# A change to a kernel

A Trainium2 kernel in raw Bass. Each change is traced through the code before it is run; then its result is given, and at the end why.

## The inputs

The reference program's inputs, by name, type and shape:

~~~text
x: float32 [64, 64, 512]
itok_B_0_7: int32 [64]
itok_B_0_6: int32 [64]
L0_cond_weights: float32 [8, 64, 64]
L0_ffn_w_gate_up: float32 [4096, 512]
L0_ffn_w_proj: float32 [512, 2048]
L1_cond_W: float32 [512, 512]
L1_cond_A: float32 [8, 16, 512]
L1_cond_Bm: float32 [8, 512, 16]
L1_cond_scalings: float32 [8]
L1_ffn_router_w: float32 [4096, 512]
L1_ffn_router_b: float32 [4096]
L1_ffn_expert_w: float32 [8, 512, 512]
L1_ffn_expert_b: float32 [8, 512]
~~~

## The kernel

This version passes the check below. Parts that the changes do not touch are left out, as marked.

~~~python
from contextlib import ExitStack
import concourse.bass as bass
from concourse import mybir
F32 = mybir.dt.float32
F32R = mybir.dt.float32r
BF16 = mybir.dt.bfloat16
I32 = mybir.dt.int32
U16 = mybir.dt.uint16
ALU = mybir.AluOpType
ACT = mybir.ActivationFunctionType
AX = mybir.AxisListType
P = 128
D = 512
DC = D // P
# ... lines 15 to 17 left out
BLK = 512
SUB = BLK // P
NBLK = T // BLK
SPB = BLK // C
HID = 4 * D
HC = HID // P
# ... lines 24 to 38 left out
FRONT_AT = {11: ("xa",), 12: ("h0",), 14: ("h1",)}
# ... lines 40 to 44 left out
PAIRS = HC // 2
def quant_of(h):
    return [3 * h + 3, 3 * h + 4, 3 * h + 5] if h < PAIRS - 1 else []
for _h in range(PAIRS):
    _j = 2 * _h
    FIRST.append(f"gu{_j}@0")
    GU_ORDER.append((0, _j))
    if _h:
        FIRST.append(f"gu{_j - 2}@1")
        GU_ORDER.append((1, _j - 2))
    FIRST += [f"q{k}" for k in quant_of(_h)[:2]]
    FIRST.append(f"gu{_j + 1}@0")
    GU_ORDER.append((0, _j + 1))
    if _h:
        FIRST.append(f"gu{_j - 1}@1")
        GU_ORDER.append((1, _j - 1))
    else:
        FIRST += ["mix0@1", "mix1@1"]
    FIRST += [f"q{k}" for k in quant_of(_h)[2:]]
SECOND = ["ss"] + [f"gu{_j}" for _j in range(HC - AHEAD, HC)] + ["t0", "t1", "xa", "h0", "h1"]
GU_ORDER += [(1, _j) for _j in range(HC - AHEAD, HC)]
REST = ["mix0", "mix1", "ss"]
# ... lines 67 to 74 stand in the diff
    if p == HC - 1:
        return (HC - 1) % RING
    return KEPT[p % len(KEPT)] % RING
def second_ring(p):
    return 1 if p == HC - 1 else p % 4
def second_freed(p):
    if p < 2:
        return HC - 1 + p
    return HC + (HC - 2 if p == HC - 1 else p - 3)
def use(i, name):
    if isinstance(i, int):
        if i < 2 and f"{name}@{i}" in FIRST:
            n = FIRST.index(f"{name}@{i}")
        elif i == 0:
            n = FIRST.index(name)
        elif i == 1:
            n = len(FIRST) + SECOND.index(name)
        elif i == NBLK or (i == NBLK - 1 and name == "h1"):
            n = len(FIRST) + len(SECOND) + (NBLK - 3) * len(REST) + len(LAST) + TAIL.index(name if i == NBLK else "last h1")
        elif i == NBLK - 1:
            n = len(FIRST) + len(SECOND) + (NBLK - 3) * len(REST) + LAST.index(name)
        else:
            n = len(FIRST) + len(SECOND) + (i - 2) * len(REST) + REST.index(name)
        return n, n
    base = len(FIRST) + len(SECOND) - 2 * len(REST) + REST.index(name)
    return i * len(REST) + base, base
# ... lines 101 to 104 left out
assert len(REST) % 2 == 0 and len(FIRST) % 2 == 0 and len(SECOND) % 2 == 0
def build(nc, x, idx7, idx6, cond_w, w_ffn, WcT, AT, Bt, scal, rwT, rb, ewT, eb, out):
# ... lines 107 to 112 left out
    with root:
        def sb(name, shape, dt, ctx=root):
            return ctx.enter_context(nc.sbuf_tensor(name, shape, dt))
        def pb(name, shape, ctx=root, dt=F32):
            return ctx.enter_context(nc.psum_tensor(name, shape, dt))
        def sem(name):
            return root.enter_context(nc.semaphore(name))
        ident = sb("ident", [P, P], F32)
        pa = ExitStack()
# ... lines 122 to 125 left out
        x_mix = sb("x_mix", [P, SUB, D], F32, pa)
# ... lines 127 to 130 left out
        mixw = sb("mixw", [P, SUB, P], F32, pa)
        mixw1 = sb("mixw1", [P, SUB, P], F32, pa)
# ... lines 133 to 138 left out
        py = ExitStack()
# ... lines 140 to 152 left out
        x_res = sb("x_res", [P, SUB, D], F32, pa)
        sq = sb("sq", [P, BLK], F32, pa)
        sumsq = sb("sumsq", [P, BLK], F32, pa)
        ones_col = sb("ones_col", [P, 1], F32, pa)
        var = sb("var", [P, SUB], F32, pa)
        inv = sb("inv", [P, SUB], F32, pa)
        minus_half = sb("minus_half", [P, SUB], F32, pa)
        subject_i = sb("subject_i", [1, NB_SAMPLES], I32, pa)
        idx_i = sb("idx_i", [P, NB_SAMPLES], I32, pa)
        adapter_i = sb("adapter_i", [P, 1], I32, pa)
        adapter_f = sb("adapter_f", [P, 1], F32, pa)
        scal_sb = sb("scal_sb", [P, 1], F32, pa)
        lmask = sb("lmask", [P, NB_SAMPLES], F32, pa)
        pq = ExitStack()
        q_raw = sb("q_raw", [P, 3, UW], F32, pq)
        q_mag = sb("q_mag", [P, 3, UW], BF16, pq)
        q_sign = sb("q_sign", [P, 3, UW], BF16, pq)
        q_scale = sb("q_scale", [P, UW], BF16, pq)
        q_gap = sb("q_gap", [P, UW], BF16, pq)
        q_res = sb("q_res", [P, 2, UW], BF16, pq)
        pq.close()
        x1t_hi = sb("x1t_hi", [P, DC, BLK], F32R, pa)
        x1t_lo = sb("x1t_lo", [P, DC, BLK], F32R, pa)
        xa = sb("xa", [P, BLK], F32, pa)
        xa_hi = sb("xa_hi", [P, BLK], F32R, pa)
# ... lines 178 to 184 stand in the diff
        rraw = sb("rraw", [P, E, DC, D], F32, raw_stack)
        raw_stack.close()
        rw_lo = sb("rw_lo", [P, E, DC, D], F32R, pbc)
        rw_hi = sb("rw_hi", [P, E, DC, D], F32R, pbc)
        hb = sb("hb", [P, 2, DC, 2, P], F32R, pbc)
        p2 = ExitStack()
        HO = D // 2
        p4 = ExitStack()
        eb_sb = sb("eb_sb", [P, E, D], F32, p4)
        p4.close()
        bias_sb = sb("bias_sb", [P, 2, E, HO], F32, p2)
        wts = sb("wts", [P, 2, 2, D], F32, p2)
        step_col = sb("step_col", [P, 4], F32, p2)
        lead_in = sb("lead_in", [P, 2, D], F32, p2)
        code_in = sb("code_in", [P, 2, 2, D], BF16, p2)
        half_in = sb("half_in", [P, 2, 4, HO], U16, p2)
        digits = sb("digits", [P, 2, D], F32, p2)
        c_ring = sb("c_ring", [P, 4, E], F32, p2)
        L = sb("L", [P, 2, E, HO], F32, p2)
        p3 = ExitStack()
        acc = sb("acc", [P, 2, D], F32, p3)
        xin = sb("xin", [P, 2, D], F32, p3)
# ... lines 207 to 216 left out
        spare = [pb(f"spare{s}", [P, 2, HO], p2) for s in range(4)]
        plane = [pb(f"plane{s}", [P, 2, HO], p2) for s in range(4)]
        p2.close()
        p3 = ExitStack()
        ex = [pb(f"ex{s}", [P, D], p3) for s in range(E)]
# ... lines 222 to 237 left out
        subject_in = sem("subject_in")
        xmix_in = sem("xmix_in")
        mixw_in = sem("mixw_in")
        mixw0_in = sem("mixw0_in")
        xres_in = sem("xres_in")
        xmix1_in = sem("xmix1_in")
        mixw1_in = sem("mixw1_in")
        hid1_out = [sem(f"hid1_out{s}") for s in range(RING)]
        hid1_in = [sem(f"hid1_in{s}") for s in range(RING)]
        qraw_in = [sem(f"qraw_in{b}") for b in range(3)]
        filled = sem("filled")
        drained = sem("drained")
        act_half = sem("act_half")
        gate_ready = sem("gate_ready")
        hi_ready = sem("hi_ready")
        sq_ready = sem("sq_ready")
        lo_ready = sem("lo_ready")
        ss_ready = sem("ss_ready")
        proj_done = sem("proj_done")
        inv_ready = sem("inv_ready")
        x1_ready = sem("x1_ready")
        x1_stored = sem("x1_stored")
# ... lines 260 to 265 stand in the diff
        q_in = sem("q_in")
        q_step = sem("q_step")
        table_in = sem("table_in")
        mean_ready = sem("mean_ready")
        q_done = sem("q_done")
        w_done = sem("w_done")
        rraw_in = [sem(f"rraw_in{e}") for e in range(E)]
        rhi = sem("rhi")
        rlo = sem("rlo")
        braw_in = sem("braw_in")
        b_const = sem("b_const")
        seeded = sem("seeded")
        hb_in = [sem("hb_in0"), sem("hb_in1")]
        plane_filled = sem("plane_filled")
        evac = sem("evac")
        tour = sem("tour")
        lead_ready = sem("lead_ready")
        lead_out = [sem("lead_out0"), sem("lead_out1")]
        half_out = [sem("half_out0"), sem("half_out1")]
        signs = sem("signs")
        placed = sem("placed")
        joined = sem("joined")
        half_in_done = sem("half_in_done")
        dec = sem("dec")
        decoded = sem("decoded")
        eraw_in = [sem(f"eraw_in{e}") for e in range(E)]
        ehi = sem("ehi")
        elo = sem("elo")
        eb_in = sem("eb_in")
        x1_in = [sem("x1_in0"), sem("x1_in1")]
        ex_filled = sem("ex_filled")
        w_ready = sem("w_ready")
        spill_in = [sem("spill_in0"), sem("spill_in1")]
        summed = sem("summed")
        bias_step = sem("bias_step")
        ex_seeded = sem("ex_seeded")
        exp_step = sem("exp_step")
        out_done = [sem("out_done0"), sem("out_done1")]
        block = root.enter_context(nc.Block())
        A_USES = len(FIRST) + len(SECOND) + (NBLK - 2) * len(REST) + len(TAIL)
        def l1_use(l, name):
            return use(l + 1, name)
        def act_halves(i, k):
            if isinstance(i, int) and i == 0:
                return k
            return 2 + (i - 1) * 6 + k
        def l1_halves(l, k):
            if isinstance(l, int) and l == NBLK - 1:
                return 2 + (NBLK - 1) * 6 + k
            return act_halves(l + 1, 2 + k)
        XB = x.rearrange("(i s p) t -> i p s t", s=SUB, p=P)
        X1B = x1_dram.rearrange("(i s p) t -> i p s t", s=SUB, p=P)
        X1L = x1_dram.rearrange("(i b p) (c a j) -> i a p c b j", p=TOK, b=BLK // TOK, a=P // TOK, j=TOK)
        HB = h_dram.rearrange("(i s) p c v k -> i c v p s k", s=SUB)
        HT = h_dram.rearrange("n p c v k -> n p (c v k)")
        OT = out.rearrange("(n p) d -> n p d", p=P)
        X1T = x1_dram.rearrange("(n p) d -> n p d", p=P)
        def split_slot(i, j):
            if isinstance(i, int) and i == 1:
                r = second_ring(j)
                hi, lo = (hid_hi, hid_lo) if r < 2 else (y_hi, y_lo)
                return hi[:, r % 2, :], lo[:, r % 2, :]
            return hid_hi[:, j % 2, :], hid_lo[:, j % 2, :]
        def one(ap, i):
            if isinstance(i, int):
                return ap[i]
            names = " ".join("abcdef"[:len(ap.shape) - 1])
            return ap[bass.ds(i, 1)].rearrange(f"z {names} -> (z a) {names[2:]}"
                                               .replace("(z a)", "(z a)"))
        @block.sync
        def _(sp):
            def gather_mix(i, w, done, samples=range(SPB)):
                for q in samples:
                    v = sp.value_load(subject_i[0:1, bass.ds(i * SPB + q, 1)], min_val=0, max_val=E - 1)
# ... lines 340 to 344 left out
            def keep_hid(j):
                sp.wait_ge(drained, use(1, f"gu{j}")[0] + 1)
# ... lines 347 to 360 left out
            sp.dma_start(x_res[:, :, :], one(XB, 1)).then_inc(xmix1_in, 16)
# ... lines 362 to 365 left out
            for k in range(5, NU):
# ... lines 367 to 372 left out
                if k == 9:
                    sp.wait_ge(drained, use(1, "mix1")[0] + 1)
                    sp.dma_start(x_mix[:, :, :], WcT.rearrange("(c p) n -> p c n", p=P)).then_inc(raw_small, 16)
                    sp.dma_start(x_res[:, :, :], one(XB, 0)).then_inc(xres_in, 16)
# ... lines 377 to 392 left out
            sp.wait_ge(drained, use(2, "mix1")[0] + 1)
            sp.dma_start(x_mix[:, :, :], one(XB, 3)).then_inc(xmix_in, 16)
            gather_mix(3, mixw, mixw_in)
            sp.wait_ge(lo_ready, 2 * HC)
            sp.wait_ge(ss_ready, 2 * HC)
            rows_for_turning(1)
            with sp.Fori(4, NBLK) as i:
                mixed = sp.snap(use(i - 1, "mix1")[0] + 1)
                sp.wait_ge(drained, mixed)
                sp.dma_start(x_mix[:, :, :], one(XB, i)).then_inc(xmix_in, 16)
                gather_mix(i, mixw, mixw_in)
                sp.wait_ge(x1t_ready, sp.snap(i * 2 - 6))
                rows_for_turning(i - 2)
            def send_h(l, u):
                sp.wait_ge(drained, l1_use(l, f"h{u}")[0] + 1)
                for b in range(2):
                    for v in range(2):
                        sp.dma_start(HB[l, 2 * u + b, v], ht[:, b, v, :].bitcast(F32).rearrange("p (s k) -> p s k", k=P))\
                            .then_inc(h_stored, 16)
            sp.wait_ge(drained, use(NBLK - 1, "mix1")[0] + 1)
            sp.wait_ge(x1t_ready, 2 * (NBLK - 3))
            rows_for_turning(NBLK - 2)
            sp.wait_ge(x1t_ready, 2 * (NBLK - 2))
            sp.dma_start(bias_sb[:, :, :, :], rb).then_inc(braw_in, 16)
# ... lines 417 to 426 stand in the diff
            send_h(NBLK - 1, 1)
            sp.wait_ge(h_stored, 128 * NBLK)
            def spill_lead(n, u):
                sp.dma_start(one(lead_dram, n), lead[:, u, :]).then_inc(lead_out[u], 16)
            def spill_half(n, s):
                sp.dma_start(one(code_dram, n)[:, s * (2 * D):(s + 1) * (2 * D)],
                             half_code[:, s, :, :].bitcast(BF16).rearrange("p q n -> p (q n)")).then_inc(half_out[s], 16)
            def load_lead(n, u):
                sp.dma_start(lead_in[:, u, :], one(lead_dram, n)).then_inc(spill_in[u], 16)
            def load_halves(n):
                sp.dma_start(half_in[:, :, :, :].bitcast(BF16).rearrange("p s q n -> p (s q n)"), one(code_dram, n)).then_inc(half_in_done, 16)
            def spill(n, u, first, both, second):
                sp.wait_ge(joined, first)
                spill_half(n, 0)
                sp.wait_ge(lead_ready, both)
                spill_lead(n, u)
                sp.wait_ge(joined, second)
                spill_half(n, 1)
            for u in range(2):
                sp.wait_ge(plane_filled, (u + 1) * PT)
                load_h(2 + u, u)
                spill(u, u, 2 * u + 1, 2 * u + 2, 2 * u + 2)
# ... lines 449 to 520 left out
        def _(pool):
# ... lines 522 to 528 left out
            nc.gpsimd.memset(ident[:, :], 0.0).then_inc(ident_ready, 1)
            pool.wait_ge(ident_ready, 1)
            nc.gpsimd.affine_select(out=ident[:, :], in_=ident[:, :], compare_op=ALU.not_equal, fill=1.0,
# ... lines 532 to 534 left out
            def power(i):
                pool.wait_ge(drained, use(i + 1, "ss")[0] + 1)
                if not (isinstance(i, int) and i == 0):
                    pool.wait_ge(x1_ready, i * SUB)
# ... lines 539 to 544 left out
        def _(act):
            def small_weights():
                act.wait_ge(raw_small, 32)
                nc.scalar.activation(a_hi[:, :, :], a_raw[:, :, :], ACT.Copy).then_inc(w_hi_ready, 1)
                nc.scalar.activation(b_hi[:, :], b_raw[:, :], ACT.Copy).then_inc(w_hi_ready, 1)
            def linear_weights():
                act.wait_ge(raw_small, 48)
                act.wait_ge(filled, use(1, f"gu{HC - 1}")[0] + 1)
                nc.scalar.activation(wc_hi[:, :, :], x_mix[:, :, :], ACT.Copy).then_inc(w_hi_ready, 1)
            def mix(i):
                y = y1_hi if isinstance(i, int) and i == 1 else y_hi
                for u in range(2):
                    n, s = use(i, f"mix{u}")
                    act.wait_ge(filled, n + 1)
                    nc.scalar.activation(y[:, 2 * u:2 * u + 2, :], slot[s % 2][:, :, :], ACT.Copy)\
                        .then_inc(act_half, 1)
# ... lines 561 to 566 left out
            def quant_mean(k):
# ... lines 568 to 570 left out
                nc.scalar.activation(q_scale[:, :], slot[s % 2][:, :, :].rearrange("p a n -> p (a n)"), ACT.Copy).then_inc(mean_ready, 1)
            def quant_out(k):
                act.wait_ge(q_done, k + 1)
                what, j = UNITS[k]
                if what == "up":
                    nc.scalar.activation(wgu[:, :, 2 * j * P:(2 * j + 2) * P],
                                         q_res[:, k % 2, :].rearrange("p (c k) -> p c k", c=DC), ACT.Copy).then_inc(w_done, 1)
                else:
                    nc.scalar.activation(wpj[:, 2 * j:2 * j + 2, :],
                                         q_res[:, k % 2, :].rearrange("p (c k) -> p c k", c=2), ACT.Copy).then_inc(w_done, 1)
            def silu(i, j):
                n, s = use(i, f"gu{j}")
                act.wait_ge(filled, n + 1)
                if isinstance(i, int) and i < 2:
                    k = gu_count(i, j)
                    if k >= 2:
                        act.wait_ge(drained, use(GU_ORDER[k - 2][0], f"gu{GU_ORDER[k - 2][1]}")[0] + 1)
                else:
                    k = j
                    act.wait_ge(drained, (use(i, f"gu{j - 2}")[0] if j >= 2 else use(i, "mix0")[0]) + 1)
                nc.scalar.activation(gate[:, k % 2, :], slot[s % 2][:, 0, :], ACT.Silu).then_inc(gate_ready, 1)
            def high(i, j, h):
# ... lines 593 to 597 left out
                elif not (first_block(i) and j < 2):
                    act.wait_ge(proj_done, i * HC + (j - 1))
                nc.scalar.activation(split_slot(i, j)[0], h, ACT.Copy).then_inc(hi_ready, 1)
# ... lines 601 to 610 left out
            def hidden(i, j, square=True):
                act.wait_ge(drained, use(i, f"gu{j}")[0] + 1)
# ... lines 613 to 615 left out
            def second_hidden(p):
                j = SECOND_ORDER[p]
                if j in KEPT or j == HC - 1:
                    act.wait_ge(drained, use(1, f"gu{j}")[0] + 1)
# ... lines 620 to 622 left out
            def turn(l, u):
                n, s = l1_use(l, f"t{u}")
                act.wait_ge(filled, n + 1)
                nc.scalar.activation(x1t_hi[:, 2 * u:2 * u + 2, :], slot[s % 2][:, :, :], ACT.Copy).then_inc(act_half, 1)
                if u == 1 and not (isinstance(l, int) and l == NBLK - 1):
                    act.wait_ge(x1_stored, (l + 1) * 16)
                    act.dma_start(x_res[:, :, :], one(XB, l + 1)).then_inc(xres_in, 16)
            def turned(l, u):
                act.wait_ge(cols_ready, 4 * (l - 1) + 2 * (u + 1))
                nc.scalar.activation(x1t_hi[:, 2 * u:2 * u + 2, :], cols[:, :, :], ACT.Copy).then_inc(act_half, 1)
            def next_rows(l):
                act.wait_ge(x1_stored, (l + 1) * 16)
                act.dma_start(x_res[:, :, :], one(XB, l + 1)).then_inc(xres_in, 16)
            def adapt(l):
                act.wait_ge(xa_masked, l + 1)
                nc.scalar.activation(xa_hi[:, :], xa[:, :], ACT.Copy).then_inc(xa_hi_ready, 1)
            def copy_h(l, u):
                n, s = l1_use(l, f"h{u}")
                act.wait_ge(filled, n + 1)
                if u == 1:
                    act.wait_ge(h_stored, l * 128 + 64)
                elif not (isinstance(l, int) and l == 0):
                    act.wait_ge(h_stored, l * 128)
                nc.scalar.activation(ht[:, :, 0, :], slot[s % 2][:, :, :], ACT.Copy).then_inc(act_half, 1)
            def send_h(l, u):
                n, s = l1_use(l, f"h{u}")
                act.wait_ge(drained, n + 1)
                for b in range(2):
                    for v in range(2):
                        dst = HB[l, 2 * u + b, v] if isinstance(l, int) else \
                            HB[bass.ds(l, 1), 2 * u + b, v].rearrange("z p s k -> (z p) s k")
                        act.dma_start(dst, ht[:, b, v, :].bitcast(F32).rearrange("p (s k) -> p s k", k=P))\
                            .then_inc(h_stored, 16)
            def store_h(l, u):
                copy_h(l, u)
                send_h(l, u)
            def store_x1(i):
                act.wait_ge(x1_ready, (i + 1) * SUB)
                act.dma_start(one(X1B, i), x_res[:, :, :]).then_inc(x1_stored, 16)
# ... lines 662 to 673 left out
            for h in range(PAIRS):
# ... lines 675 to 683 left out
                act.wait_ge(drained, use(0, f"gu{j}")[0] + 1)
# ... lines 685 to 692 left out
                act.wait_ge(drained, use(0, f"gu{j + 1}")[0] + 1)
# ... lines 694 to 707 left out
            small_weights()
            linear_weights()
            for p in range(4, HC):
                second_hidden(p)
                if p in (5, 6):
                    turn(0, p - 5)
                if p == 8:
                    adapt(0)
                if p == 10:
                    store_h(0, 0)
                if p == 13:
                    store_h(0, 1)
            def block(i):
                mix(i)
                for j in range(HC):
                    silu(i, j)
                    if j == 0:
                        store_x1(i - 1)
                    hidden(i, j)
                    if j == 2:
                        next_rows(i - 1)
                    if j in (9, 10):
# ... lines 730 to 737 stand in the diff
                block(i)
            block(NBLK - 1)
            def split_router(e):
                act.wait_ge(rraw_in[e], 16)
                nc.scalar.activation(rw_hi[:, e, :, :], rraw[:, e, :, :], ACT.Copy).then_inc(rhi, 1)
            def seed(s, b):
                nc.scalar.activation(plane[b][:, :, :], bias_sb[:, s, 2 * b:2 * b + 2, :], ACT.Copy).then_inc(seeded, 1)
            act.wait_ge(proj_done, NBLK * HC)
            split_router(0)
            split_router(1)
            copy_h(NBLK - 2, 1)
            act.wait_ge(x1_ready, NBLK * SUB)
# ... lines 750 to 756 stand in the diff
            for b in range(1, 4):
                seed(0, b)
            split_router(3)
            split_router(4)
            copy_h(NBLK - 1, 0)
            split_router(5)
            split_router(6)
            split_router(7)
            copy_h(NBLK - 1, 1)
            def evacuate(n, s):
                for b in range(4):
                    act.wait_ge(plane_filled, n * PT + (4 * s + b + 1))
                    nc.scalar.activation(L[:, s, 2 * b:2 * b + 2, :], plane[b][:, :, :], ACT.Copy).then_inc(evac, 1)
                    act.wait_ge(evac, n * PT + (4 * s + b + 1))
                    seed(1 - s, b)
            def evacuate_last(s, b):
                act.wait_ge(plane_filled, (NT - 1) * PT + 2 * b + s + 1)
                bank = spare[b] if s else plane[b]
                nc.scalar.activation(L[:, s, 2 * b:2 * b + 2, :], bank[:, :, :], ACT.Copy).then_inc(evac, 1)
            def seed_spare(b):
                nc.scalar.activation(spare[b][:, :, :], bias_sb[:, 1, 2 * b:2 * b + 2, :], ACT.Copy).then_inc(seeded, 1)
# ... lines 778 to 822 left out
            def split_expert(e):
                act.wait_ge(eraw_in[e], 16)
                nc.scalar.activation(ew_hi[:, e, :, :], eraw[:, e, :, :], ACT.Copy).then_inc(ehi, 1)
# ... lines 826 to 848 left out
            def seed_expert(n, e):
                act.wait_ge(exp_step, n * E + (e + 1))
                nc.scalar.activation(ex[e][:, :], eb_sb[:, e, :], ACT.Copy).then_inc(ex_seeded, 1)
# ... lines 852 to 870 left out
        def _(dve):
# ... lines 872 to 879 left out
            def small_weights():
                dve.wait_ge(w_hi_ready, 2)
                nc.vector.tensor_tensor(a_lo[:, :, :], a_raw[:, :, :],
                                        a_hi[:, :, :].bitcast(F32), ALU.subtract).then_inc(w_lo_ready, 1)
                nc.vector.tensor_tensor(b_lo[:, :], b_raw[:, :], b_hi[:, :].bitcast(F32), ALU.subtract).then_inc(w_lo_ready, 1)
# ... lines 885 to 893 left out
            def linear_weights():
                dve.wait_ge(w_hi_ready, 3)
                nc.vector.tensor_tensor(wc_lo[:, :, :], x_mix[:, :, :], wc_hi[:, :, :].bitcast(F32), ALU.subtract).then_inc(w_lo_ready, 1)
            def mix(i):
                hi, lo = (y1_hi, y1_lo) if isinstance(i, int) and i == 1 else (y_hi, y_lo)
                for u in range(2):
                    n, s = use(i, f"mix{u}")
                    dve.wait_ge(act_half, act_halves(i, u) + 1)
                    nc.vector.tensor_tensor(lo[:, 2 * u:2 * u + 2, :], slot[s % 2][:, :, :],
                                            hi[:, 2 * u:2 * u + 2, :].bitcast(F32), ALU.subtract).then_inc(drained, 1)
            def quant_scale(k):
                n, s = use(0, f"q{k}")
                dve.wait_ge(filled, n + 1)
                nc.vector.tensor_scalar(q_scale[:, :], slot[s % 2][:, :, :].rearrange("p a n -> p (a n)"),
                                        SCALE_FLOOR, None, ALU.max).then_inc(drained, 1)
            def quant_floor(k):
                dve.wait_ge(mean_ready, (k - 1) // 3)
                nc.vector.tensor_scalar(q_scale[:, :], q_scale[:, :], SCALE_FLOOR, None, ALU.max).then_inc(drained, 1)
            def quant_gap(k):
                n, s = use(0, f"q{k}")
                mag, res_k = q_mag[:, k % 3, :], q_res[:, k % 2, :]
                dve.wait_ge(drained, n + 1)
                nc.vector.tensor_tensor(q_gap[:, :], q_scale[:, :], mag, ALU.subtract).then_inc(q_step, 1)
# ... lines 917 to 933 left out
            def product(i, j):
# ... lines 935 to 940 left out
                nc.vector.tensor_tensor(hid[:, j % 2, :], gate[:, g, :], slot[s % 2][:, 1, :], ALU.mult).then_inc(drained, 1)
            def second_product(j):
# ... lines 943 to 946 left out
                nc.vector.tensor_tensor(hid1[:, j % RING, :], gate[:, gu_count(1, j) % 2, :], slot[s % 2][:, 1, :],
                                        ALU.mult).then_inc(drained, 1)
            def low(i, j, h):
# ... lines 950 to 955 left out
                elif not (first_block(i) and j < 2):
                    dve.wait_ge(proj_done, i * HC + (j - 1))
                hi, lo = split_slot(i, j)
                nc.vector.tensor_tensor(lo, h, hi.bitcast(F32), ALU.subtract).then_inc(lo_ready, 1)
            def squares(i, j):
                dve.wait_ge(sq_ready, i * HC + (j + 1))
                if j == 0:
                    if not first_block(i):
                        dve.wait_ge(filled, use(i, "ss")[0] + 1)
# ... lines 965 to 976 left out
            def finish(i):
                n, s = use(i + 1, "ss")
# ... lines 979 to 982 left out
                nc.vector.tensor_scalar(var[:, :], slot[s % 2][:, 0, 0:SUB], 1.0 / HID, EPS, ALU.mult, ALU.add).then_inc(drained, 1)
                dve.wait_ge(inv_ready, i + 1)
                dve.wait_ge(xres_in, 16 * (i + 1))
                for k in range(SUB):
                    nc.vector.scalar_tensor_tensor(x_res[:, k, :], pj[k][:, :], inv[:, k:k + 1], x_res[:, k, :],
                                                   ALU.mult, ALU.add).then_inc(x1_ready, 1)
            def turn(l, u):
                n, s = l1_use(l, f"t{u}")
                dve.wait_ge(act_half, l1_halves(l, u) + 1)
                nc.vector.tensor_tensor(x1t_lo[:, 2 * u:2 * u + 2, :], slot[s % 2][:, :, :],
                                        x1t_hi[:, 2 * u:2 * u + 2, :].bitcast(F32), ALU.subtract).then_inc(drained, 1)
            def turned(l, u):
# ... lines 995 to 999 left out
                dve.wait_ge(act_half, l1_halves(l, u) + 1)
                nc.vector.tensor_tensor(x1t_lo[:, 2 * u:2 * u + 2, :], cols[:, :, :],
                                        x1t_hi[:, 2 * u:2 * u + 2, :].bitcast(F32), ALU.subtract).then_inc(x1t_ready, 1)
            def adapt(l):
                n, s = l1_use(l, "xa")
# ... lines 1005 to 1009 left out
                nc.vector.tensor_tensor(xa[:, :].rearrange("p (b c) -> p b c", c=C),
# ... lines 1011 to 1013 left out
                nc.vector.tensor_tensor(xa_lo[:, :], xa[:, :], xa_hi[:, :].bitcast(F32), ALU.subtract).then_inc(drained, 1)
            def split_h(l, u):
                n, s = l1_use(l, f"h{u}")
                dve.wait_ge(act_half, l1_halves(l, 2 + u) + 1)
                nc.vector.tensor_tensor(ht[:, :, 1, :], slot[s % 2][:, :, :], ht[:, :, 0, :].bitcast(F32),
                                        ALU.subtract).then_inc(drained, 1)
# ... lines 1020 to 1052 left out
            second_product(HC - 2)
            for p in range(1, 4):
                second_hidden(p)
            second_product(HC - 1)
            small_weights()
            linear_weights()
            for p in range(4, HC):
                second_hidden(p)
                if p in (5, 6):
                    turn(0, p - 5)
                if p == 8:
                    adapt(0)
                if p == 10:
                    split_h(0, 0)
                if p == 13:
                    split_h(0, 1)
            def block(i):
                mix(i)
                finish(i - 1)
                for j in range(HC):
                    hidden(i, j)
                    if j in (9, 10):
# ... lines 1075 to 1081 stand in the diff
            with dve.Fori(2, NBLK - 1) as i:
                block(i)
            block(NBLK - 1)
            def split_router(e):
                dve.wait_ge(rhi, e + 1)
                nc.vector.tensor_tensor(rw_lo[:, e, :, :], rraw[:, e, :, :], rw_hi[:, e, :, :].bitcast(F32),
                                        ALU.subtract).then_inc(rlo, 1)
            finish(NBLK - 1)
            split_router(0)
# ... lines 1091 to 1097 stand in the diff
            split_router(4)
            split_h(NBLK - 1, 0)
            for e in range(5, E):
                split_router(e)
            split_h(NBLK - 1, 1)
            for q in range(4):
                nc.vector.memset(step_col[:, q:q + 1], STEP[q]).then_inc(b_const, 1)
            tt = nc.vector.tensor_tensor
            FIELD = 0x7F800000
            FOLD = 0x7B80
            def join(n, s):
                dve.wait_ge(placed, n * 8 + 4 * (s + 1))
                if not (isinstance(n, int) and n == 0):
                    dve.wait_ge(half_out[s], n * 16)
                bits = sgn[:, s, :].bitcast(U16).rearrange("p (e n) -> p e n", e=E)
                tt(half_code[:, s, :, :], bits[:, 0:4, :], bits[:, 4:8, :], ALU.bitwise_or).then_inc(joined, 1)
            def decode(n, k):
                u = k % 2
                dve.wait_ge(half_in_done, n * 16 + 16)
                tt(half_in[:, :, 0:2, :], half_in[:, :, 0:2, :], half_in[:, :, 2:4, :], ALU.bitwise_or).then_inc(dec, 1)
                dve.wait_ge(dec, n * 4 + 1)
                nc.vector.scalar_tensor_tensor(digits[:, 1, :].rearrange("p (s n) -> p s n", s=2), half_in[:, :, 0, :], 2.0,
# ... lines 1120 to 1124 left out
                tt(digits[:, 1, :], digits[:, 1, :], digits[:, 0, :], ALU.subtract).then_inc(dec, 1)
# ... lines 1126 to 1136 left out
            def half(n, s, u, trip, joins=True, scratch=None):
# ... lines 1138 to 1164 left out
                step(tt(L[:, s, 0:4, :], L[:, s, 0:4, :], m2.unsqueeze(1).to_broadcast([P, 4, HO]), ALU.subtract))
                step(tt(L[:, s, 4:8, :], L[:, s, 4:8, :], m2.unsqueeze(1).to_broadcast([P, 4, HO]), ALU.subtract))
# ... lines 1167 to 1169 left out
                tt(lead[:, u, s * HO:(s + 1) * HO], m1, m2, ALU.subtract).then_inc(lead_ready, 1)
# ... lines 1171 to 1199 left out
            def split_expert(e):
                dve.wait_ge(ehi, e + 1)
                nc.vector.tensor_tensor(ew_lo[:, e, :, :], eraw[:, e, :, :], ew_hi[:, e, :, :].bitcast(F32),
                                        ALU.subtract).then_inc(elo, 1)
# ... lines 1204 to 1254 left out
        def _(pe):
            mm = nc.tensor.matmul
            def take(n):
                if not (isinstance(n, int) and n < 2):
                    pe.wait_ge(drained, n - 1)
            def mix(i):
# ... lines 1261 to 1269 left out
                data, w = (x_res, mixw1) if second else (x_mix, mixw)
                for u in range(2):
                    n, s = use(i, f"mix{u}")
                    take(n)
                    for b in range(2):
                        c = 2 * u + b
                        for k in range(SUB):
                            last = mm(slot[s % 2][:, b, k * P:(k + 1) * P], data[:, k, c * P:(c + 1) * P], w[:, k, :],
                                      start=True, stop=True)
                    last.then_inc(filled, 1)
            def quant(k):
# ... lines 1281 to 1283 left out
                for b in range(2):
                    last = mm(slot[s % 2][:, b, :], group_mean[:, :], q_mag[:, k % 3, b * D:(b + 1) * D], start=True, stop=True)
                last.then_inc(filled, 1)
# ... lines 1287 to 1290 left out
            def gu(i, j):
                n, s = use(i, f"gu{j}")
                take(n)
                if j == 0:
                    pe.wait_ge(drained, use(i, "mix1")[0] + 1)
# ... lines 1296 to 1298 left out
                for g in range(2):
                    r = 2 * j + g
                    for c in range(DC):
                        for v, y in enumerate((hi, lo)):
                            last = mm(slot[s % 2][:, g, :], wgu[:, c, r * P:(r + 1) * P], y[:, c, :],
                                      start=(c == 0 and v == 0), stop=(c == DC - 1 and v == 1))
                last.then_inc(filled, 1)
            def proj(i, j, w=None):
# ... lines 1307 to 1309 left out
                    pe.wait_ge(w_done, UNITS.index(("down", j // 2)) + 1)
                if j == 0 and not first_block(i):
                    pe.wait_ge(x1_ready, i * SUB)
                for k in range(SUB):
                    for v, h in enumerate(split_slot(i, j)):
                        last = mm(pj[k][:, :], h[:, k * P:(k + 1) * P], wpj[:, w, :],
                                  start=(j == 0 and v == 0), stop=(j == HC - 1 and v == 1))
                last.then_inc(proj_done, 1)
            def squares(i):
                n, s = use(i + 1, "ss")
                take(n)
                pe.wait_ge(ss_ready, (i + 1) * HC)
                for k in range(SUB):
                    last = mm(slot[s % 2][:, 0, k:k + 1], sumsq[:, k * P:(k + 1) * P], ones_col[:, :], start=True, stop=True)
                last.then_inc(filled, 1)
            def turn(l, u):
                pe.wait_ge(x1_ready, (l + 1) * SUB)
                n, s = l1_use(l, f"t{u}")
                take(n)
                for b in range(2):
                    c = 2 * u + b
                    for k in range(SUB):
# ... lines 1332 to 1342 stand in the diff
                for q, (w, y, c) in enumerate(prods):
                    last = mm(slot[s % 2][:, 0, :], w[:, c, :], y[:, c, :], start=(q == 0), stop=(q == len(prods) - 1))
                last.then_inc(filled, 1)
            def linear(l, u):
                n, s = l1_use(l, f"h{u}")
                take(n)
                for b in range(2):
                    o = slice((2 * u + b) * P, (2 * u + b + 1) * P)
                    q = 0
                    for c in range(DC):
                        for w, y in ((wc_hi, x1t_hi), (wc_hi, x1t_lo), (wc_lo, x1t_hi)):
                            mm(slot[s % 2][:, b, :], w[:, c, o], y[:, c, :], start=(q == 0), stop=False)
                            q += 1
                    if u == 0 and b == 0:
                        pe.wait_ge(drained, l1_use(l, "xa")[0] + 1)
                    mm(slot[s % 2][:, b, :], b_hi[:, o], xa_hi[:, :], start=False, stop=False)
                    mm(slot[s % 2][:, b, :], b_hi[:, o], xa_lo[:, :], start=False, stop=False)
                    last = mm(slot[s % 2][:, b, :], b_lo[:, o], xa_hi[:, :], start=False, stop=True)
                last.then_inc(filled, 1)
            pe.wait_ge(dconst, 4 + P // GROUP)
            quant(0)
            again(9)
# ... lines 1365 to 1387 left out
            pe.wait_ge(ident_ready, 2)
            proj(0, HC - 1)
            squares(0)
            for j in range(HC - AHEAD, HC):
                gu(1, j)
            for p in range(HC - 1):
                proj(1, p, SECOND_ORDER[p])
                if p in (1, 2):
                    turn(0, p - 1)
                if p == 5:
                    adapt(0)
                if p == 7:
                    linear(0, 0)
                if p == 10:
                    linear(0, 1)
            def block(i):
                mix(i)
                proj(i - 1, HC - 1)
                squares(i - 1)
                for j in range(HC):
                    gu(i, j)
                    if j >= 1:
# ... lines 1410 to 1416 stand in the diff
            with pe.Fori(2, NBLK - 1) as i:
                block(i)
            block(NBLK - 1)
            proj(NBLK - 1, HC - 1)
            squares(NBLK - 1)
            def group(n, u, trip, s, b, first=False, bank=None):
                o = slice(s * HO, (s + 1) * HO)
                if s == 0 and b == 0:
                    pe.wait_ge(hb_in[u], trip * 16 + 16)
                if first and s == 0:
                    pe.wait_ge(rlo, 2 * b + 2)
                pe.wait_ge(seeded, n * PT + (4 * s + b + 1))
                w = slice(2 * b, 2 * b + 2)
                bank = plane[b] if bank is None else bank
                for c in range(DC):
                    mm(bank[:, :, :], hb[:, u, c, 0, :], rw_hi[:, w, c, o], start=False, stop=False,
                       skip_group_check=True)
                    mm(bank[:, :, :], hb[:, u, c, 1, :], rw_hi[:, w, c, o], start=False, stop=False,
                       skip_group_check=True)
                    last = mm(bank[:, :, :], hb[:, u, c, 0, :], rw_lo[:, w, c, o], start=False, stop=True,
                              skip_group_check=True)
                last.then_inc(plane_filled, 1)
            def router(n, u, trip):
                for s in range(2):
                    for b in range(4):
# ... lines 1442 to 1448 stand in the diff
            linear(NBLK - 1, 1)
            for s in range(2):
                for b in range(4):
                    if s or b:
                        group(0, 0, 0, s, b, first=True)
            router(1, 1, 0)
            router(2, 0, 1)
            with pe.Fori(1, NT // 2 - 1) as m:
                router(m * 2 + 1, 1, m)
                router(m * 2 + 2, 0, m + 1)
            for b in range(4):
                group(NT - 1, 1, NT // 2 - 1, 0, b)
                group(NT - 1, 1, NT // 2 - 1, 1, b, bank=spare[b])
            def experts(m, u):
                pe.wait_ge(hb_in[u], (m + NT // 2) * 16 + 16)
                for e in range(E):
                    pe.wait_ge(ex_seeded, m * (2 * E) + (u * E - E + e + 1))
                    for c in range(DC):
                        mm(ex[e][:, :], hb[:, u, c, 0, :], ew_hi[:, e, c, :], start=False, stop=False, skip_group_check=True)
                        mm(ex[e][:, :], hb[:, u, c, 1, :], ew_hi[:, e, c, :], start=False, stop=False, skip_group_check=True)
                        last = mm(ex[e][:, :], hb[:, u, c, 0, :], ew_lo[:, e, c, :], start=False, stop=(c == DC - 1),
                                  skip_group_check=True)
                    last.then_inc(ex_filled, 1)
            def first_experts():
# ... lines 1473 to 1480 left out
                for e in range(E):
                    pe.wait_ge(elo, e + 1)
                    for c in range(DC):
                        last = mm(ex[e][:, :], hb[:, 0, c, 0, :], ew_lo[:, e, c, :], start=False, stop=(c == DC - 1))
                    last.then_inc(ex_filled, 1)
# ... lines 1486 to 1522 left out
~~~

## The check

Each version is built for the chip and then run in the instruction-level simulator with its race detector on. The run must end, and the outputs must be finite and agree with the reference within bounds. A version can fail by a data race, a semaphore race, a deadlock, NaN or inf, wrong values, a read of memory that it has not written, or a refusal by the build. The simulator fills memory that was never written with NaN and refuses most reads of bytes that still belong to an earlier tile.

## Change 1, to the kernel above

~~~diff
--- before.py
+++ after.py
@@ -67,8 +67,8 @@
 for _j in range(HC):
     REST.append(f"gu{_j}")
     REST += FRONT_AT.get(_j, ())
-LAST = [name for name in REST if name != "h1"]
-TAIL = ["ss", "last h1", "t0", "t1", "xa", "h0", "h1"]
+LAST = [name for name in REST if name not in ("h0", "h1")] + ["h0"]
+TAIL = ["ss", "last h1", "t0", "xa", "h0", "h1"]
 KEPT = list(range(HC - RING, HC - 1))
 SECOND_ORDER = KEPT + list(range(HC - RING)) + [HC - 1]
 def second_slot(p):
@@ -178,7 +178,9 @@
         xa_lo = sb("xa_lo", [P, BLK], F32R, pa)
         ht = sb("ht", [P, 2, 2, BLK], F32R, pa)
         slot = [pb(f"slot{s}", [P, 2, BLK], pa) for s in range(2)]
-        pj = [pb(f"pj{s}", [P, D], pa) for s in range(SUB)]
+        pj_low = [pb(f"pj{s}", [P, D], pa) for s in range(2)]
+        pj_high = pb("pj2", [P, 2, D], pa)
+        pj = [pj_low[0][:, :], pj_low[1][:, :], pj_high[:, 0, :], pj_high[:, 1, :]]
         pa.close()
         pbc = ExitStack()
         raw_stack = ExitStack()
@@ -260,6 +262,8 @@
         xa_masked = sem("xa_masked")
         xa_hi_ready = sem("xa_hi_ready")
         h_stored = sem("h_stored")
+        last_turned = sem("last_turned")
+        last_turn_low = sem("last_turn_low")
         rows_back = sem("rows_back")
         cols_ready = sem("cols_ready")
         x1t_ready = sem("x1t_ready")
@@ -417,10 +421,11 @@
             sp.wait_ge(drained, use(NBLK - 1, f"gu{HC - 1}")[0] + 1)
             for e in range(E):
                 sp.dma_start(rraw[:, e, :, :].rearrange("p c o -> p (c o)"), rwT[e]).then_inc(rraw_in[e], 16)
-                if e == 1:
+                if e == 2:
                     sp.wait_ge(proj_done, NBLK * HC)
                     load_h(0, 0)
-                if e == 2:
+                    send_h(NBLK - 2, 0)
+                if e == 4:
                     send_h(NBLK - 2, 1)
             load_h(1, 1)
             send_h(NBLK - 1, 0)
@@ -730,8 +735,10 @@
                         turned(i - 1, j - 9)
                     if j == 11:
                         adapt(i - 1)
-                    if j == 12:
+                    if j == 12 and not isinstance(i, int):
                         store_h(i - 1, 0)
+                    if j == HC - 1 and isinstance(i, int):
+                        copy_h(i - 1, 0)
                     if j == 14 and not isinstance(i, int):
                         store_h(i - 1, 1)
             with act.Fori(2, NBLK - 1) as i:
@@ -750,7 +757,8 @@
             act.wait_ge(braw_in, 16)
             seed(0, 0)
             turn(NBLK - 1, 0)
-            turn(NBLK - 1, 1)
+            act.wait_ge(last_turned, 1)
+            nc.scalar.activation(x1t_hi[:, 2:4, :], pj_high[:, :, :], ACT.Copy).then_inc(act_half, 1)
             store_x1(NBLK - 1)
             split_router(2)
             adapt(NBLK - 1)
@@ -1075,7 +1083,7 @@
                         turned(i - 1, j - 9)
                     if j == 11:
                         adapt(i - 1)
-                    if j == 12:
+                    if j == (HC - 1 if isinstance(i, int) else 12):
                         split_h(i - 1, 0)
                     if j == 14 and not isinstance(i, int):
                         split_h(i - 1, 1)
@@ -1091,7 +1099,9 @@
             split_router(1)
             split_h(NBLK - 2, 1)
             turn(NBLK - 1, 0)
-            turn(NBLK - 1, 1)
+            dve.wait_ge(act_half, l1_halves(NBLK - 1, 1) + 1)
+            nc.vector.tensor_tensor(x1t_lo[:, 2:4, :], pj_high[:, :, :], x1t_hi[:, 2:4, :].bitcast(F32), ALU.subtract)\
+                .then_inc(last_turn_low, 1)
             split_router(2)
             adapt(NBLK - 1)
             split_router(3)
@@ -1332,11 +1342,21 @@
                         last = nc.tensor.transpose(slot[s % 2][:, b, k * P:(k + 1) * P],
                                                    x_res[:, k, c * P:(c + 1) * P], ident[:, :])
                 last.then_inc(filled, 1)
+            def turn_rest(l):
+                pe.wait_ge(x1_ready, (l + 1) * SUB)
+                for b in range(2):
+                    for k in range(SUB):
+                        last = nc.tensor.transpose(pj_high[:, b, k * P:(k + 1) * P],
+                                                   x_res[:, k, (2 + b) * P:(3 + b) * P], ident[:, :])
+                last.then_inc(last_turned, 1)
             def adapt(l):
                 n, s = l1_use(l, "xa")
                 take(n)
-                if isinstance(l, int) and l in (0, NBLK - 1):
+                if isinstance(l, int) and l == 0:
                     pe.wait_ge(drained, l1_use(l, "t1")[0] + 1)
+                elif isinstance(l, int) and l == NBLK - 1:
+                    pe.wait_ge(drained, l1_use(l, "t0")[0] + 1)
+                    pe.wait_ge(last_turn_low, 1)
                 else:
                     pe.wait_ge(x1t_ready, l * 2)
                 prods = [(w, y, c) for c in range(DC) for w, y in ((a_hi, x1t_hi), (a_hi, x1t_lo), (a_lo, x1t_hi))]
@@ -1410,7 +1430,7 @@
                         proj(i, j - 1)
                     if j == 11:
                         adapt(i - 1)
-                    if j == 12:
+                    if j == (HC - 1 if isinstance(i, int) else 12):
                         linear(i - 1, 0)
                     if j == 14 and not isinstance(i, int):
                         linear(i - 1, 1)
@@ -1442,7 +1462,7 @@
                         group(n, u, trip, s, b)
             linear(NBLK - 2, 1)
             turn(NBLK - 1, 0)
-            turn(NBLK - 1, 1)
+            turn_rest(NBLK - 1)
             group(0, 0, 0, 0, 0, first=True)
             adapt(NBLK - 1)
             linear(NBLK - 1, 0)
~~~

### Trace

1. Hunks, in diff order.
 - `LAST`/`TAIL`: "h0" moves to the end of `LAST`; "t1" leaves `TAIL`. Use indices, hence `slot[s % 2]` and `drained` counts, change.
 - PSUM: `pj2`, `pj3` become one tensor `pj_high` [P, 2, 512]; `pj` becomes a list of APs.
 - Two new semaphores, `last_turned` and `last_turn_low`.
 - sync: `load_h(0, 0)` moves from e == 1 to e == 2, `send_h(NBLK - 2, 0)` is new there, and `send_h(NBLK - 2, 1)` moves to e == 4.
 - act: in the last block `store_h(i - 1, 0)` at j 12 becomes `copy_h` at j 15; the last `turn(.., 1)` becomes a copy from `pj_high`.
 - dve: `split_h(i - 1, 0)` moves to j 15; the last turn's low half reads `pj_high`.
 - pe: new `turn_rest`; `adapt` waits change; `linear(i - 1, 0)` moves to j 15; `turn(NBLK - 1, 1)` becomes `turn_rest`.

2. Do the use numbers still match issue order? HC = 2048/128 = 16, so `REST` has 3 + 16 + 3 = 22 names. New `LAST` is mix0, mix1, ss, gu0..gu11 (3..14), xa (15), gu12..gu15 (16..19), h0 (20): 21 names, as before. PE in the last block issues gu11, proj 10, adapt, gu12..gu15, proj 14, `linear(i - 1, 0)`, then `proj(NBLK - 1, HC - 1)` and ss, last h1, t0, xa, h0, h1. That is `LAST` followed by the six names of `TAIL`. DVE increments `drained` in the same order: the product of gu15, `split_h(.., 0)`, then `finish`, `split_h(NBLK - 2, 1)`, `turn(.., 0)`, `adapt`, and two more `split_h`. The orders agree.

3. Does the `take` before h0 block? `pe.wait_ge(drained, n - 1)` with n at 20 asks that uses through 18 (gu14) be drained. That product needs `gate` and a filled slot, both earlier. For ss (21) it asks for gu15. No cycle.

4. Do the `act_half` counts hold? The last block issues mix0, mix1, two turned halves, h0 at j 15, then `copy_h(NBLK - 2, 1)`: six, as `act_halves` expects. Next come t0 (k = 0), the new `pj_high` copy (k = 1), and the h copies (k = 2, 3). DVE waits for `l1_halves(NBLK - 1, 1) + 1`, exactly after the new copy.

5. Can `ht` be overwritten before its store? `copy_h(NBLK - 2, 0)` waits for `h_stored` >= (NBLK - 2) * 128. The sync `send_h` waits for `drained` at h0 + 1 and adds 4 * 16 = 64. `copy_h(NBLK - 2, 1)` waits for `l * 128 + 64`. The second `send_h` completes 128, which `copy_h(NBLK - 1, 0)` waits for. Ordered.

6. Does the sync queue deadlock? It issues rraw 0, 1, 2, waits for `proj_done`, loads hb, sends h0, issues rraw 3 and 4, then waits for h1. Before h1, act and dve need only rraw 0 and 1; act's `split_router(2)` needs rraw 2, already issued. PE's `group(0, 0, 0, 0, 0)` needs hb and `rlo` 2, both available. No cycle appears. rraw[2] is now issued before the `proj_done` wait. The bytes it lands on belong to buffers allocated in left-out lines 122 to 125, so this cannot be decided here.

7. Is `pj_high` free when `turn_rest` writes it? It waits for `x1_ready` >= NBLK * SUB; the increments are on `finish`'s reads of `pj[k]`. Act reads after `last_turned`, DVE after `act_half`. PE `adapt` waits for `last_turn_low`, so both x1t halves are complete. Ordered.

8. Which later tensors share these banks? `slot` takes 2 + 2 banks (0..3) and `pj` banks 4..7. After `pa.close()`, `spare0..3` take 0..3 and `plane0..3` take 4..7, each [P, 2, 256] fp32 = 2 KiB. So `pj_high` is `plane[2]` and `plane[3]`. Could the ACT seeds of planes 2 and 3 race with DVE's `pj_high` read? The seeds follow act's `adapt(NBLK - 1)`, which waits for `xa_masked`. The chain is last_turn_low, PE `adapt`, `filled`, DVE mask, `xa_masked`. Every access is ordered before the seeds. During that time `seed(0, 0)` and `group(0, 0, 0, 0, 0)` use bank 4 only. No bank conflict.

9. What do the written bits of banks 6 and 7 look like at those seeds? `group` accumulates with `start=False` from its first matmul onto data that ACT wrote with `seed`. The Trainium skill's PSUM page states that ACT writes neither set nor clear `has_written`, and that a matmul without `first_mm` adds where the bit is set and overwrites where it is clear. The seed therefore survives only if the bank's last TensorE users left every bit set.

10. Before the change, those users were `proj` matmuls: `mm(pj[k][:, :], ...)` over all 512 columns of one bank, with `start` only at j == 0 and v == 0. All 512 columns end with bits set, and the seed is kept. Plane 0 and plane 1 still have that history.

11. After the change, the last users of banks 6 and 7 are `nc.tensor.transpose(pj_high[:, b, k * P:(k + 1) * P], ...)`, k = 0..3, 128 columns each. The PSUM page describes transposes packed into one bank as each carrying the first-matmul flag, and says that flag clears the bits of the whole 2 KiB bank on the quadrants written, then sets only the output's. No start argument is printed here, so the default is taken to be that flag: a transpose is a complete product that must overwrite, and these write over the old projection sums whose bits are set. Without the flag a matmul would add to those sums.

12. Run by hand for bank 6: k = 0 clears 512 and sets 0..127; k = 1 clears all and sets 128..255; k = 2 leaves 256..383; k = 3 leaves only 384..511. Bank 7 ends the same. ACT then seeds 512 bias values in each. The first matmul of `group(0, 0, 0, 0, 2)`, at c = 0, spans all 512 columns: 384..511 add to the seed, 0..383 overwrite it and set the bits. With HO = 256, the bias is lost for all 256 outputs of expert 4 and for the first 128 of expert 5; `b = 3` loses it likewise for experts 6 and 7.

13. Does it last? Afterwards all bits are set, so `seed(1, b)` and later tiles are right. Only the first half of tile 0 is affected, in 128 tokens. Spares on banks 0..3 stay safe, because their last slot uses are the full-width `linear` h0 and h1 matmuls. `skip_group_check=True` means the group check does not object to `group`.

14. Operands: the ACT copy of [P, 2, 512] and the DVE subtract with one PSUM input have the same forms as the slot versions. Both are legal.

15. Weighing: ordering, counts and slots close. The remaining fault is certain on every schedule if the transposes carry the first flag: the seeded biases of planes 2 and 3 are overwritten on 384 of 512 columns for tile 0. The values stay finite and no access is unordered. The forecast is wrong values; the residual doubt is the flag default and the size of the bias against the bound.

Verdict before the run: it gives wrong values (chance of passing: 24 in 100).

### Result

The version passed the check.

## Why change 1 passed

A near version failed with a data race:

~~~text
RaceCondition: Single-core race (core 0)
READ(ht) without proper synchronization with prior op WRITE(ht) which is Activation instruction #589, but this READ is only synchronized with Activation instructions through #587. The current op is SDMA packets on HWDGE queue of SP (qSPDynamicHW) engines 0,1,2,3,4,5,6,7,8,9,10,11,12,13,14,15 (#222 on engine 0).
Prior Instruction I-2453 : ACT Activation wait:S[h_stored]>=832 out=[dt.float32r@ht_set:[[2048, 128], [1024, 2], [1, 512]]] in=[dt.float32@slot0_set:[[1024, 128], [1, 1024]], 0, 1, 0] func=ActivationFunctionType.Copy  update:S[act_half]++1
[cut]
~~~

From that version to this one:

~~~diff
--- before.py
+++ after.py
@@ -315,9 +315,6 @@
             return 2 + (i - 1) * 6 + k
         def l1_halves(l, k):
-            last = 2 + (NBLK - 1) * 6
             if isinstance(l, int) and l == NBLK - 1:
-                return last + k - (1 if k < 2 else 0)
-            if isinstance(l, int) and l == NBLK - 2 and k == 3:
-                return last + 1
+                return 2 + (NBLK - 1) * 6 + k
             return act_halves(l + 1, 2 + k)
         XB = x.rearrange("(i s p) t -> i p s t", s=SUB, p=P)
@@ -756,4 +753,5 @@
             split_router(0)
             split_router(1)
+            copy_h(NBLK - 2, 1)
             act.wait_ge(x1_ready, NBLK * SUB)
             act.wait_ge(braw_in, 16)
@@ -762,5 +760,4 @@
             act.wait_ge(last_turned, 1)
             nc.scalar.activation(x1t_hi[:, 2:4, :], pj_high[:, :, :], ACT.Copy).then_inc(act_half, 1)
-            copy_h(NBLK - 2, 1)
             store_x1(NBLK - 1)
             split_router(2)
@@ -1101,9 +1098,9 @@
             split_router(0)
             split_router(1)
+            split_h(NBLK - 2, 1)
             turn(NBLK - 1, 0)
             dve.wait_ge(act_half, l1_halves(NBLK - 1, 1) + 1)
             nc.vector.tensor_tensor(x1t_lo[:, 2:4, :], pj_high[:, :, :], x1t_hi[:, 2:4, :].bitcast(F32), ALU.subtract)\
                 .then_inc(last_turn_low, 1)
-            split_h(NBLK - 2, 1)
             split_router(2)
             adapt(NBLK - 1)
~~~

The near version broke one rule, which comes from the code: the increments of `drained` must come in the order of the use numbers. `TAIL` has "last h1" before "t0", and the DVE runs `split_h(NBLK - 2, 1)` before `turn(NBLK - 1, 0)`. So sync's `sp.wait_ge(drained, l1_use(l, f"h{u}")[0] + 1)` is met by the increment of h1's own low half. That subtract waited on `act_half`, after ACT wrote `ht`.

The near version put `turn(NBLK - 1, 0)` first on the DVE and renumbered `act_half` to suit, but left the use numbers in `TAIL` alone. After `finish`, the t0 subtract therefore supplied the count that `send_h(NBLK - 2, 1)` awaited. On ACT the t0 copy, the `pj_high` copy and `copy_h` are consecutive activations. The message fits: the write is #589 and the read is ordered only through #587, the t0 copy. Its wait `h_stored` >= 832 is 6 * 128 + 64, which is `copy_h(NBLK - 2, 1)` with NBLK = 8. The reader is likely that `send_h`'s DMA. Hunks 2, 3 and 4 restore the order, and hunk 1 restores the matching `act_half` numbers.

Another new access, the `pj_high` copy, is fenced by `x1_ready`, `last_turned`, `act_half` and `last_turn_low`, before the seeds of later planes.

The trace in hindsight. Step 2 closed the real risk by listing the DVE order; the verdict came from steps 11 to 13. Step 11 says "No start argument is printed here, so the default is taken to be that flag", step 12 then derives the lost bias from that flag, and step 15 turns it into a forecast of wrong values. The old `turn` writes transposes over used slots, so overwriting is a fair inference. That does not show how the simulator clears bits beyond the written columns, nor that the lost bias would exceed the bound for one half of tile 0. Step 15 named both doubts about flag and size, yet the stated chance was 24.

The code blamed is in the passing version: four 128-column transposes per bank of `pj_high`, then `seed` and `start=False`. The Trainium skill's PSUM page gives whole-bank clearing for a first-flag write, so bias loss on a chip remains possible and is not run. The pass shows only that this check did not reject it; which of the reasons applies is not printed.

To carry over. When work is reordered around a counter whose waits use a fixed position list, compare that list with the order in which the incrementing engine issues. A swapped pair lets one use's increment release another use's reader.
